# A change to a kernel

A Trainium2 kernel in raw Bass. Each change is traced through the code before it is run; then its result is given, and at the end why.

## The inputs

From the reference program:

~~~python
kernel_name = 'mk_decoder_postln_d1_seqx_r8_9a57c4'
~~~

The reference program's inputs, by name, type and shape:

~~~text
x: float32 [2, 256, 512]
ctx_4096: float32 [2, 512, 512]
L0_attn_ln_w: float32 [512]
L0_attn_ln_b: float32 [512]
L0_attn_Wq: float32 [512, 512]
L0_attn_Wk: float32 [128, 512]
L0_attn_Wv: float32 [128, 512]
L0_attn_Wo: float32 [512, 512]
L0_xattn_x1_scale: float32 [1]
L0_xattn_x1_zp: float32 [1]
L0_xattn_x2_scale: float32 [1]
L0_xattn_x2_zp: float32 [1]
L0_ffn_gate_qweight: int32 [64, 1376]
L0_ffn_gate_scales: float32 [4, 1376]
L0_ffn_gate_qzeros: int32 [4, 172]
L0_ffn_gate_g_idx: int32 [512]
L0_ffn_up_qweight: int32 [64, 1376]
L0_ffn_up_scales: float32 [4, 1376]
L0_ffn_up_qzeros: int32 [4, 172]
L0_ffn_up_g_idx: int32 [512]
L0_ffn_down_qweight: int32 [172, 512]
L0_ffn_down_scales: float32 [10, 512]
L0_ffn_down_qzeros: int32 [10, 64]
L0_ffn_down_g_idx: int32 [1376]
~~~

## The kernel

This version passes the check below. Parts that the changes do not touch are left out, as marked.

~~~python
from contextlib import ExitStack
import concourse.bass as bass
from concourse import mybir
F32, BF16, FP16, I32 = mybir.dt.float32, mybir.dt.bfloat16, mybir.dt.float16, mybir.dt.int32
ALU, ACT, AX = mybir.AluOpType, mybir.ActivationFunctionType, mybir.AxisListType
P = 128
B, S, D = 2, 256, 512
TILES = B * S // P
TPB = S // P
DC = D // P
HEADS, KV, DH = 32, 8, 16
REP = HEADS // KV
# ... lines 13 to 20 stand in the diff
KROWS = 4 * DH + 2
INTER = 1376
# ... lines 23 to 28 stand in the diff
PIECES = [(0, 512), (512, 512), (1024, INTER - 1024)]
def fwidth(j):
    return min(P, INTER - j * P)
# ... lines 32 to 43 left out
SLOTS = B * SETS * PAIRS
# ... lines 45 to 50 left out
FFN_FIRST, FFN_EARLY = 8, 8
FILL = (1, 1, 0, 2, 1, 1, 1, 1, 1, 2)
DOWN_EARLY = 1
# ... lines 54 to 56 left out
def make_plan():
    ctx = [("ctx_op", (b, part, k)) for b in range(B) for part in range(2) for k in range(4)]
    plan = [("const", 0), ("wsum", 0), ("ln1_stats", 0), ("ln1", 0), ("xqT", 0), ("xqT", 1), ("ln1_stats", 1),
            ("wscale", 0), ("ln1", 1)] + ctx[:3] + [("xqT", 2)] + ctx[3:4] + [("xqT", 3)] + ctx[4:10] + \
# ... lines 61 to 76 left out
        for kind, (s, q, pair) in maxima[first:last]:
# ... lines 78 to 87 left out
    gu, down = gather[:6 * 4], gather[6 * 4:]
# ... lines 89 to 92 left out
    ffn = [("ffn", (0, j)) for j in range(FC)]
    for z, step in spread(ffn[:FFN_EARLY], half + FFN_FIRST, SLOTS):
        extra[z].append(step)
    ffn = ffn[FFN_EARLY:]
# ... lines 97 to 103 left out
    for z in range(SLOTS):
# ... lines 105 to 111 left out
        if inner:
            plan += inner + values + st + e[:1] + ms + e[1:]
        else:
# ... lines 115 to 121 stand in the diff
        fill += [("down_mm", (0, u, c)) for c in range(3)] + [("down_out", (0, u))]
    for n, step in enumerate(post):
        plan += [step] + fill[:FILL[n]]
# ... lines 125 to 146 left out
def decoder_layer(nc, x, ctx, wT, woT, ln_w, ln_b, qscal, gidx, sc_all, zq_all, qg, qu, qd, cst, shifts, out):
    plan = make_plan()
    with ExitStack() as stack:
        def sb(name, shape, dt):
            return stack.enter_context(nc.sbuf_tensor(name, shape, dt))
        def sem(name):
            return stack.enter_context(nc.semaphore(name))
# ... lines 154 to 156 left out
        tmp = sb("tmp", [P, TPB, 2, D], F32)
        region_a = sb("region_a", [P, FC * 2 * S], F32)
        w_raw = region_a[:, 0:DC * WALL].rearrange("p (c n) -> p c n", c=DC)
        wo_raw = region_a[:, DC * WALL:DC * (WALL + D)].rearrange("p (c n) -> p c n", c=DC)
# ... lines 161 to 170 stand in the diff
        qk_stack = sb("qk_stack", [P, B, HEADS + KV, S], FP16)
        w_f32 = region_a[:, FC * 2 * S - 2 * D - 128:FC * 2 * S - 128].rearrange("p (a n) -> p a n", a=2)
        w_down = [region_a[:, FC * S + j * D:FC * S + (j + 1) * D] for j in range(DOWN_EARLY)] + \
# ... lines 174 to 182 left out
        w_up_flat = w_gu[:, 1, :, :].rearrange("p c n -> p (c n)")
        z_int = w_up_flat[:, 1536:1536 + INTER].bitcast(I32).rearrange("p (j i) -> p j i", j=8)
# ... lines 185 to 193 stand in the diff
        nib16 = sb("nib16", [P, 2, 512], BF16)
        s_rows = sb("s_rows", [P, INTER], BF16)
        z_rows = sb("z_rows", [P, INTER], BF16)
        trig = sb("trig", [P, 2, S], F32)
        trig_s = corr[:, :, :].rearrange("p b (a t) -> p b a t", a=2)
        rowT = sb("rowT", [P, DC, B * S], BF16)
        onehot = sb("onehot", [P, 19, P], BF16)
        ident = sb("ident", [P, P], F32)
# ... lines 202 to 208 left out
        small = sb("small", [P, 64], F32)
# ... lines 210 to 214 left out
        mrow = sb("mrow", [P, TPB, 2, SET], F32)
        mhalf = sb("mhalf", [P, TPB, 2, SET], FP16)
        recip = sb("recip", [P, 2, 2, PAIRS], F32)
        scal = sb("scal", [P, 4], F32)
        gate_act = trig
        rowcode = probs_flat[:, 2 * D:2 * D + 3 * P].rearrange("p (m r) -> p m r", m=3)
        zq = probs_flat[:, 2 * D + 3 * P:2 * D + 3 * P + INTER // 8].bitcast(I32)
        ones = probs_flat[:, 2 * D - P:2 * D]
        diag = probs_flat[:, 0:TILES * P].rearrange("p (u t) -> p u t", u=TILES)
        w_abs = probs_flat[:, DC * D:2 * DC * D].rearrange("p (c n) -> p c n", c=DC)
        def w_halves(m, c, piece):
# ... lines 226 to 231 stand in the diff
        half_neg = small[:, 1:2]
        top, mid, unmagic = small[:, 2:3], small[:, 3:4], small[:, 36:37]
# ... lines 234 to 237 left out
        wscale = small[:, 16:20]
        k_fold = small[:, 20:21]
        inv_s = small[:, 24:26]
# ... lines 241 to 250 stand in the diff
        pv_bank = stack.enter_context(nc.psum_tensor("pv_bank", [P, 512], F32))
        act_bank = stack.enter_context(nc.psum_tensor("act_bank", [P, 512], F32))
        in_x, in_w, in_wo = [sem(f"in_x{b}") for b in range(B)], sem("in_w"), sem("in_wo")
        in_gb, in_cst, in_s = sem("in_gb"), sem("in_cst"), sem("in_s")
        in_ctx, in_q, in_sc = [sem(f"in_ctx{b}") for b in range(B)], sem("in_q"), sem("in_sc")
        in_qd, in_trig = sem("in_qd"), sem("in_trig")
# ... lines 257 to 259 left out
        bank_full, bank_free = sem("bank_full"), sem("bank_free")
        abank_full, abank_done = sem("abank_full"), sem("abank_done")
        wsum_ready, wscale_ready, w_scaled = sem("wsum_ready"), sem("wscale_ready"), sem("w_scaled")
        w_ready = sem("w_ready")
        const_ready = sem("const_ready")
        var_ready, rstd_ready = sem("var_ready"), sem("rstd_ready")
# ... lines 266 to 274 stand in the diff
        probs_used = sem("probs_used")
        oT_ready, attn_ready = sem("oT_ready"), sem("attn_ready")
        high_w, low_w = sem("high_w"), sem("low_w")
        smax_ready, power_ready, x2_halved, x2_split = sem("smax_ready"), sem("power_ready"), sem("x2_halved"), sem("x2_split")
        s_powered = sem("s_powered")
        onehotT_ready, srows_ready = sem("onehotT_ready"), sem("srows_ready")
# ... lines 281 to 286 stand in the diff
        unpacked, nib_ready = sem("unpacked"), sem("nib_ready")
# ... lines 288 to 294 stand in the diff
        for kind, i in plan:
            if kind in ("st", "pre"):
# ... lines 297 to 299 left out
        for kind, i in plan:
# ... lines 301 to 307 left out
        def wait_taken(eng, item):
            eng.wait_ge(pair_free[item % 2], item // 2 + 1)
        def wait_exp(eng, n, part):
            wait_taken(eng, st_items["st", (n, part)])
# ... lines 312 to 314 left out
        for kind, i in plan:
# ... lines 316 to 319 left out
        def unit_size(unit):
            kind, i = unit
            return (P, PIECES[i[2]][1]) if kind == "gu" else (fwidth(i), D)
# ... lines 323 to 348 left out
        def _(sp):
            xt = x.rearrange("b (u p) d -> p (b u) d", p=P)
            sp.dma_start(state[:, 0:TPB, :], xt[:, 0:TPB, :]).then_inc(in_x[0], 16)
            sp.dma_start(gb[:, 0, :], ln_w.partition_broadcast(P)).then_inc(in_gb, 16)
            sp.dma_start(gb[:, 1, :], ln_b.partition_broadcast(P)).then_inc(in_gb, 16)
            sp.dma_start(ident[:, :], cst[:, 0:P]).then_inc(in_cst, 16)
# ... lines 355 to 360 stand in the diff
            sp.dma_start(is_gu, cst[:, 4 * P + 2 * S:4 * P + 2 * S + 2]).then_inc(in_s, 16)
            sp.dma_start(zq[96:P, :], zq_all).then_inc(in_sc, 16)
            sp.dma_start(rowcode[:, :, :], cst[:, P + 2 * S:4 * P + 2 * S]).then_inc(in_s, 16)
            halves = 0
            for kind, i in plan:
                if kind == "qk":
# ... lines 367 to 389 stand in the diff
                if kind == "rowscale" and i == B - 1:
                    sp.wait_ge(w_ready, 2)
                    sp.dma_start(s_f32[0:96, :], sc_all).then_inc(in_sc, 16)
                    sp.dma_start(packed[0], qg).then_inc(in_q, 16)
# ... lines 394 to 410 left out
        def _(pe):
# ... lines 412 to 425 left out
            for kind, i in plan:
# ... lines 427 to 434 left out
                if kind == "rowscale":
# ... lines 436 to 438 left out
                    for u in range(TPB):
                        last = pe.matmul(dve_bank[k][:, u * P:(u + 1) * P], ones[:, :], diag[:, TPB * b + u, :], start=True, stop=True)
                    last.then_inc(bank_full, 1)
                if kind == "qk":
                    b, c = i
# ... lines 444 to 469 stand in the diff
                    k = ring.fill(pe, bank_free)
                    for kc in range(DC):
                        last = pe.matmul(dve_bank[k][:, :], ones16[:, :], ctx_q[:, i, kc, :],
                                         start=(kc == 0), stop=(kc == DC - 1))
                    last.then_inc(bank_full, 1)
                if kind == "onehots":
# ... lines 476 to 478 left out
                    dst = act_bank[:, :].bitcast(BF16)
                    for n in range(n0, n1):
                        last = pe.transpose(dst[:, (n - n0) * P:(n - n0 + 1) * P], onehotT[:, n, :], ident16[:, :])
                    last.then_inc(abank_full, 1)
# ... lines 483 to 495 stand in the diff
                    aring.fill(pe, abank_done)
                    dst = act_bank[:, :].bitcast(FP16)
                    for q in range(TPB):
                        last = pe.transpose(dst[0:2 * SET, q * P:(q + 1) * P],
# ... lines 500 to 523 left out
                              start=False, stop=True).then_inc(pair_full, 1)
                if kind == "st":
# ... lines 526 to 540 stand in the diff
                    s, kc = n // TPB, n % TPB
                    b, g0 = s // SETS, (SET * (s % SETS)) // REP
# ... lines 543 to 596 left out
                if kind == "ffn":
# ... lines 598 to 608 left out
                    for m in range(2):
                        for c in range(DC):
                            high, low = (h[:, col:col + w] for h in w_halves(m, c, j // 4))
                            for n, (lhs, rhs) in enumerate(((high, x2_high), (high, x2_low), (low, x2_high))):
                                last = pe.matmul(dve_bank[k][0:w, m * S:(m + 1) * S], lhs, rhs[:, c, tokens],
                                                 start=(c == 0 and n == 0), stop=(c == DC - 1 and n == 2))
                    last.then_inc(bank_full, 1)
                if kind == "down_mm":
# ... lines 617 to 626 stand in the diff
                        else:
                            pe.wait_ge(down_free, u)
                    if cut == 0 and b > 0:
                        down_k = ring.fill(pe, bank_free)
# ... lines 631 to 638 stand in the diff
        def _(act):
            aring, pairs = Ring(1), Pairs()
# ... lines 641 to 646 left out
            def evacuate_rows(t):
                aring.take(act, abank_full)
                act.activation(rowT[:, :, t * P:(t + 1) * P],
                               act_bank[:, 0:D // 2].bitcast(BF16).rearrange("p (c t) -> p c t", c=DC),
                               ACT.Copy).then_inc(abank_done, 1)
            def cast(n):
                kk, nn = unit_size(units[n])
                act.wait_ge(unpacked, n + 1)
# ... lines 655 to 662 stand in the diff
                    for n, (a, e) in enumerate(((WQ, WK), (WK, WV), (WV, WALL))):
                        act.activation(w_abs[:, :, 0:e - a], w_raw[:, :, a:e], ACT.Abs,
                                       accum_out=wsum[:, n:n + 1]).then_inc(wsum_ready, 1)
                        act.wait_ge(wsum_ready, n + 1)
                    act.wait_ge(in_wo, 16)
# ... lines 668 to 679 stand in the diff
                if kind == "qk":
# ... lines 681 to 686 stand in the diff
                    act.wait_ge(vscale_ready, i // TPB + 1)
                    act.wait_ge(v_cleared, 1)
                    act.activation(v_rows[:, i, :, 0:DH], act_bank[:, 0:P].rearrange("p (g d) -> p g d", g=KV),
                                   ACT.Copy, scale=row_s[:, i, 1:2]).then_inc(abank_done, 1)
# ... lines 691 to 724 left out
                if kind == "pre":
                    n = units.index(i)
                    kk, nn = unit_size(i)
                    a = pairs.take(act)
                    if n >= 2:
                        wait_taken(act, st_items[units[n - 2]])
# ... lines 731 to 740 stand in the diff
                    if s >= 2:
                        act.wait_ge(m_stacked[s % 2], 32 * (s // 2))
                    act.activation(maxT[:, s % 2, :], act_bank[0:2 * SET, 0:S // 2].bitcast(FP16), ACT.Copy).then_inc(abank_done, 1)
                if kind == "st":
                    n, part = i
# ... lines 746 to 774 left out
                if kind == "x2_T":
# ... lines 776 to 779 left out
                    for u in range(TPB):
                        t = TPB * i + u
                        act.wait_ge(abank_done, taken["x2_T", i, u])
                        act.activation(x2_high[:, :, t * P:(t + 1) * P], tmp[:, u, 0, :].rearrange("p (c t) -> p c t", c=DC),
                                       ACT.Copy).then_inc(x2_halved, 1)
                if kind == "ffn":
                    b, j = i
                    n = b * FC + j
# ... lines 788 to 796 stand in the diff
            steps = [0]
            def done(ins):
# ... lines 799 to 809 stand in the diff
                    for t in [TPB * i[0] + i[1]] if kind == "down_out" else range(TPB * i, TPB * i + TPB):
                        n += 1
# ... lines 812 to 823 stand in the diff
                    done(pool.tensor_copy(f[:, 0, :], gix[:, :]))
                    gu_cols, d_cols = slice(0, 2 * DC), slice(2 * DC, 19)
# ... lines 826 to 828 left out
                    for cols, g in ((gu_cols, GU), (d_cols, GD)):
                        done(pool.tensor_scalar(f[:, 0, cols], f[:, 2, cols], 0.0, float(g - 1), ALU.max, ALU.min))
                    for k in range(19):
# ... lines 832 to 837 stand in the diff
                    pool.wait_ge(s_split, 2)
                    pool.tensor_tensor(s_rest[0:96, :], s_f32[0:96, :], s_part[0:96, :], ALU.subtract).then_inc(s_rest_ready, 1)
# ... lines 840 to 854 left out
        def _(dve):
            ring = Ring(2)
            steps, lns, scaled = [0], [0], [0]
            def link(*instructions):
                for ins in instructions:
                    steps[0] += 1
                    ins.then_inc(dve_step, 1)
                dve.wait_ge(dve_step, steps[0])
# ... lines 863 to 890 left out
            for kind, i in plan:
# ... lines 892 to 900 left out
                if kind == "wscale":
# ... lines 902 to 913 left out
                    dve.scalar_tensor_tensor(out=ss_off12, in0=ss_off1, scalar=float(D), in1=off2,
                                             op0=ALU.mult, op1=ALU.mult).then_inc(const_ready, 1)
                if kind == "weights":
                    for b in range(B):
                        link(*[dve.tensor_tensor(row_s[:, t, 1:2], row_s[:, t, 0:1], wmean[:, 2:3], ALU.mult)
# ... lines 919 to 929 stand in the diff
                    dve.tensor_scalar(wo_q[:, :, :], wo_q[:, :, :], 1.0, -1.0, ALU.min, ALU.max).then_inc(w_ready, 1)
# ... lines 931 to 933 left out
                if kind == "ln1":
# ... lines 935 to 951 left out
                    link(*[dve.tensor_scalar(diag[:, t, :], ident[:, :], row_s[:, t, 0:1], None, ALU.mult)
                           for u, t in enumerate(tiles)])
                    dve.sem_inc(diag_ready, 1)
# ... lines 955 to 961 stand in the diff
                if kind in ("qk", "qk_end"):
                    n = qk_steps.index(i) if kind == "qk" else len(qk_steps)
                    if kind == "qk":
# ... lines 965 to 968 left out
                        dve.scalar_tensor_tensor(out=rot, in0=dve_bank[k][:, :], scalar=fold,
                                                 in1=trig_s[:, b, :, :].rearrange("p a t -> p (a t)"),
                                                 op0=ALU.mult, op1=ALU.mult).then_inc(bank_free, 1)
# ... lines 972 to 979 stand in the diff
                            dve.wait_ge(halves_ready, n - 1)
# ... lines 981 to 1005 stand in the diff
                        dve.wait_ge(halves_ready, len(qk_steps))
                    k = ring.take(dve, bank_full)
                    dve.tensor_scalar(corr[:, b, :], dve_bank[k][:, :], ss_off1, ss_off12, ALU.mult, ALU.add).then_inc(bank_free, 1)
# ... lines 1009 to 1013 left out
                if kind == "split_end":
# ... lines 1015 to 1023 stand in the diff
                    k = ring.take(dve, bank_full)
                    dve.tensor_reduce(mrow[:, q, 0, 2 * pair:2 * pair + 2],
                                      dve_bank[k][:, :].rearrange("p (e k) -> p e k", e=2), AX.X, ALU.max).then_inc(bank_free, 1)
                if kind == "max_end":
                    s, q = i
# ... lines 1029 to 1035 stand in the diff
                    n = units.index((kind, i))
# ... lines 1037 to 1050 stand in the diff
                    if n + 2 < len(units):
                        unpack(n + 2)
# ... lines 1053 to 1117 left out
                if kind == "ffn":
                    b, j = i
                    n = b * FC + j
                    w = fwidth(j)
                    k = ring.take(dve, bank_full)
# ... lines 1123 to 1129 stand in the diff
                if kind == "down_out":
                    b, u = i
                    t = TPB * b + u
                    if b == 0:
                        dve.wait_ge(down_full, u + 1)
                        src, freed = pv_bank, down_free
# ... lines 1136 to 1142 stand in the diff
                    dve.sem_inc(out_ready, 1)
def kernel(**inputs):
# ... lines 1145 to 1150 left out
    part = np.arange(P)
# ... lines 1152 to 1178 left out
        row = part % 32 - r0
        code[m] = np.where((row >= 0) & (row < g), row, -1)
    gu_rows = (part[:, None] % 32 < 2 * GU).astype(np.float32)
    cst = np.concatenate([np.eye(P), cos, sin, np.broadcast_to(code.reshape(1, -1), (P, 3 * P)),
                          gu_rows, 1 - gu_rows], axis=1).astype(np.float32)
# ... lines 1184 to 1211 left out
~~~

## The check

Each version is built for the chip and then run in the instruction-level simulator with its race detector on. The run must end, and the outputs must be finite and agree with the reference within bounds. A version can fail by a data race, a semaphore race, a deadlock, NaN or inf, wrong values, a read of memory that it has not written, or a refusal by the build. The simulator fills memory that was never written with NaN and refuses most reads of bytes that still belong to an earlier tile. The race detector takes semaphore waits and drains, with what follows from them, as order. Queue order serves between TensorE's matmuls and transposes, except in the row-tile case below; on another engine it does not order a compute instruction's write after an earlier compute instruction's read, whatever the distance. It also counts as data races, when nothing orders them, two engines on one PSUM bank and 32-partition quadrant, reads included; two matmuls from different row tiles of one tiling mode into one bank and quadrant; and two Pool instructions in which different Q7 cores both read or both write the same 16 partitions, the cores being counted from each operand's start partition. A wait on an engine's compute instruction covers its earlier compute instructions. Most reads of SBUF or PSUM bytes last written under another tensor's name are refused, padding included.

## Change 1, to the kernel above

~~~diff
--- before.py
+++ after.py
@@ -13,8 +13,6 @@
 QKC = (HEADS + KV) * DH // P
 WQ, WK, WV = 0, HEADS * DH, (HEADS + KV) * DH
 WALL = (HEADS + 2 * KV) * DH
-HALF = P // 2
-QKW = P + HALF
 SET = 8
 SETS = HEADS // SET
 PAIRS = SET // 2
@@ -23,6 +21,7 @@
 FC = -(-INTER // P)
 GU, GD = D // P, INTER // P
 MAGIC = 12582912.0
+H_DOWN, H_UP = 2.0 ** -29, 2.0 ** 29
 QB = 127.0
 LN_EPS = 1e-5
 ACT_MIN = 1e-5
@@ -115,7 +114,7 @@
             plan += ms[:1] + st + e[:1] + ms[1:] + values + e[1:]
         if z in (8, 9):
             plan += [("ctx_sum", z - 8)]
-    plan += [("pv", SLOTS // 2 - 1), ("norm", B * SETS - 1)]
+    plan += [("pv", SLOTS // 2 - 1), ("norm", B * SETS - 1), ("last_high", 0)]
     post = post_steps(1)
     fill = ffn[:]
     for u in range(TPB):
@@ -161,10 +160,11 @@
         s_f32 = region_a[:, 0:INTER]
         s_rest = region_a[:, INTER:2 * INTER]
         s_part = region_a[:, 2 * INTER:2 * INTER + INTER // 2].bitcast(BF16)
-        hT = region_a[:, 0:FC * S].rearrange("p (j t) -> p j t", j=FC)
-        tern = sb("tern", [P, DC * (QKC * QKW + P)], BF16)
-        w_qk = tern[:, 0:DC * QKC * QKW].rearrange("p (k n) -> p k n", n=QKW)
-        w_v = tern[:, DC * QKC * QKW:DC * (QKC * QKW + P)].rearrange("p (c n) -> p c n", c=DC)
+        h_high, h_low = (region_a[:, n * FC * S // 2:(n + 1) * FC * S // 2].bitcast(FP16).rearrange("p (j t) -> p j t", j=FC)
+                         for n in range(2))
+        tern = sb("tern", [P, DC * (WALL + WV)], BF16)
+        w_q = tern[:, 0:DC * WALL].rearrange("p (c n) -> p c n", c=DC)
+        w_swap = tern[:, DC * WALL:DC * (WALL + WV)].rearrange("p (c n) -> p c n", c=DC)
         x2_high, x2_low = (tern[:, n * DC * B * S:(n + 1) * DC * B * S].bitcast(FP16).rearrange("p (c t) -> p c t", c=DC)
                            for n in range(2))
         wo_q = sb("wo_q", [P, DC, D], BF16)
@@ -185,9 +185,8 @@
         onehotT = w_up_flat[:, 3 * INTER - 19 * P // 2:3 * INTER].bitcast(BF16).rearrange("p (k r) -> p k r", k=19)
         ctx_raw = w_gu[:, 0, 0:3, :].rearrange("p c n -> p (c n)")[:, 0:B * DC * D].rearrange(
             "p (b c n) -> p b c n", b=B, c=DC)
-        w_turn = w_up_flat[:, 0:DC * QKC * P]
-        qk_halves = [m.bitcast(FP16).rearrange("p (c a t) -> p c a t", a=2, c=QKC)
-                     for m in (w_up_flat[:, 0:QKC * S], region_a[:, FC * 2 * S - QKC * S:])]
+        qk_halves = [m.bitcast(FP16).rearrange("p (c a t) -> p c a t", a=2, c=QKC + 1)
+                     for m in (w_up_flat[:, 0:(QKC + 1) * S], region_a[:, FC * 2 * S - (QKC + 1) * S:])]
         packed = [w_gu[:, m, DC - 1, :].bitcast(I32) for m in range(2)]
         packed_down = sb("packed_down", [P, 3, D], I32)
         nibbles = sb("nibbles", [P, 2, 512], I32)
@@ -226,6 +225,11 @@
             n0, nn = PIECES[piece]
             both = w_gu[:, m, c, n0:n0 + nn].bitcast(FP16)
             return both[:, 0:nn], both[:, nn:2 * nn]
+        def down_halves(j):
+            both = w_down[j][0:fwidth(j), :].bitcast(FP16)
+            return both[:, 0:D], both[:, D:2 * D]
+        def unit_halves(unit):
+            return w_halves(*unit[1]) if unit[0] == "gu" else down_halves(unit[1])
         def tmp16(u):
             return tmp[:, u, 0, 0:D // 2].bitcast(BF16)
         magic = small[:, 0:1]
@@ -241,10 +245,11 @@
         off1, off2, ss = small[:, 26:27], small[:, 27:28], small[:, 28:29]
         ss_off1, ss_off2, ss_off12 = small[:, 29:30], small[:, 30:31], small[:, 31:32]
         r_term = small[:, 32:36]
-        s_max, s_top = small[:, 41:42], small[:, 42:43]
-        s_bits = small[:, 43:46].bitcast(I32)
-        power = small[:, 46:48]
-        row_power, gate_half, gate_up_half = small[:, 48:49], small[:, 49:50], small[:, 50:51]
+        s_max, s_top = small[:, 41:42], small[:, 42:44]
+        s_bits = small[:, 44:50].bitcast(I32)
+        power = small[:, 54:58]
+        row_power, gate_half, out_scale = small[:, 58:59], small[:, 59:60], small[:, 60:61]
+        down_power = small[:, 61:62]
         is_gu = small[:, 52:54]
         st_bank = stack.enter_context(nc.psum_tensor("st_bank", [P, 4, 512], F32))
         dve_bank = [stack.enter_context(nc.psum_tensor(f"dve_bank{i}", [P, 512], F32)) for i in range(2)]
@@ -266,9 +271,8 @@
         norm_ready, scaled_ready = sem("norm_ready"), sem("scaled_ready")
         diag_ready, vscale_ready = sem("diag_ready"), sem("vscale_ready")
         rowq_ready = sem("rowq_ready")
-        halves_ready = sem("halves_ready")
-        scratch_ready = [[sem(f"scratch_ready{b}_{g}") for g in range(3)] for b in range(B)]
-        stack_ready = [[sem(f"stack_ready{b}_{g}") for g in range(2)] for b in range(B)]
+        halves_ready, stack_ready = sem("halves_ready"), [sem(f"stack_ready{b}") for b in range(B)]
+        scratch_ready = sem("scratch_ready")
         v_cleared, rows_cleared = sem("v_cleared"), sem("rows_cleared")
         ctx_step, ctx_ready = sem("ctx_step"), sem("ctx_ready")
         m_ready, m_stacked = sem("m_ready"), [sem(f"m_stacked{a}") for a in range(2)]
@@ -281,6 +285,7 @@
         x1_ready, x1_scaled, x1_rounded, x1_cast = sem("x1_ready"), sem("x1_scaled"), sem("x1_rounded"), sem("x1_cast")
         x2_ready = sem("x2_ready")
         tanh_ready, h_ready = sem("tanh_ready"), sem("h_ready")
+        h_halved, h_split = sem("h_halved"), sem("h_split")
         turned_ready, high_ready = sem("turned_ready"), sem("high_ready")
         s_split, s_rest_ready = sem("s_split"), sem("s_rest_ready")
         z_ints_ready, z_ready = sem("z_ints_ready"), sem("z_ready")
@@ -288,7 +293,7 @@
         centred_ready = sem("centred_ready")
         down_full, down_free = sem("down_full"), sem("down_free")
         out_ready, stored = sem("out_ready"), sem("stored")
-        scratch = nc.dram_tensor("qk_scratch", [B, QKC, 2, P, S], FP16, kind="Internal").ap()
+        scratch = nc.dram_tensor("qk_scratch", [B, QKC + 1, P, 2, S], FP16, kind="Internal").ap()
         units = gather_units()
         qk_steps = [i for kind, i in plan if kind == "qk"]
         st_items, n = {}, 0
@@ -355,6 +360,7 @@
             sp.dma_start(w_raw, wT).then_inc(in_w, 16)
             sp.dma_start(state[:, TPB:, :], xt[:, TPB:, :]).then_inc(in_x[1], 16)
             sp.dma_start(wo_raw, woT).then_inc(in_wo, 16)
+            sp.dma_start(trig[:, :, :], cst[:, P:P + 2 * S]).then_inc(in_trig, 16)
             sp.dma_start(scal[:, :], qscal).then_inc(in_s, 16)
             sp.dma_start(shift[:, :], shifts).then_inc(in_s, 16)
             sp.dma_start(gix[:, :], gidx).then_inc(in_s, 16)
@@ -367,23 +373,16 @@
                     b, c = i
                     halves += 1
                     sp.wait_ge(halves_ready, halves)
-                    part = 0 if c == QKC - 1 else 1 if c == 0 else 2
-                    sp.dma_start(scratch[b, c].rearrange("a p t -> p a t"), qk_halves[b][:, c, :, :]).then_inc(scratch_ready[b][part], 16)
-                    rows = [(r, qk_stack[DH * r:DH * (r + 1), b, :, :]) for r in range(4)]
-                    if c == 0:
-                        sp.wait_ge(scratch_ready[b][0], 16)
-                        for r, dst in rows:
-                            sp.dma_start(dst[:, HEADS:, :].rearrange("d j t -> d (j t)"),
-                                         scratch[b, QKC - 1, r % 2].rearrange("(d j) t -> d (j t)", d=DH)).then_inc(stack_ready[b][0], 16)
-                        sp.wait_ge(scratch_ready[b][1], 16)
-                        for r, dst in rows:
-                            sp.dma_start(dst[:, 0:SET, :].rearrange("d j t -> d (j t)"),
-                                         scratch[b, 0, r // 2].rearrange("(d j) t -> d (j t)", d=DH)).then_inc(stack_ready[b][0], 16)
-                    if c == QKC - 2:
-                        sp.wait_ge(scratch_ready[b][2], 16 * (QKC - 2))
-                        for r, dst in rows:
-                            sp.dma_start(dst[:, SET:HEADS, :].rearrange("d (c j) t -> d c (j t)", j=SET),
-                                         scratch[b, 1:QKC - 1, r // 2].rearrange("c (d j) t -> d c (j t)", d=DH)).then_inc(stack_ready[b][1], 16)
+                    n = 2 if c == QKC - 1 else 1
+                    sp.dma_start(scratch[b, c:c + n].rearrange("c p a t -> p c (a t)"),
+                                 qk_halves[b][:, c:c + n, :, :].rearrange("p c a t -> p c (a t)")).then_inc(scratch_ready, 16)
+                    if halves % QKC == 0:
+                        sp.wait_ge(scratch_ready, 16 * halves)
+                        for r, a, kc in ((0, 0, QKC - 1), (1, 0, QKC), (2, 1, QKC), (3, 1, QKC - 1)):
+                            dst = qk_stack[DH * r:DH * (r + 1), b, :, :]
+                            src = scratch[b, :, :, a, :].rearrange("c (j d) t -> d (c j) t", d=DH)
+                            sp.dma_start(dst[:, 0:HEADS, :], src[:, 0:HEADS, :]).then_inc(stack_ready[b], 16)
+                            sp.dma_start(dst[:, HEADS:, :], src[:, kc * KV:(kc + 1) * KV, :]).then_inc(stack_ready[b], 16)
                 if kind == "weights":
                     for b in range(B):
                         sp.dma_start(ctx_raw[:, b, :, :], ctx[:, b, :, :]).then_inc(in_ctx[b], 16)
@@ -444,26 +443,27 @@
                     pe.wait_ge(w_ready, 1)
                     pe.wait_ge(abank_done, taken["xqT", TPB * b + TPB - 1, TPB * b + TPB - 1])
                     k = ring.fill(pe, bank_free)
-                    for a in range(2):
+                    for a, w in enumerate((w_q, w_swap)):
                         for kc in range(DC):
-                            last = pe.matmul(dve_bank[k][:, a * S:(a + 1) * S], w_qk[:, kc * QKC + c, a * HALF:a * HALF + P],
+                            last = pe.matmul(dve_bank[k][:, a * S:(a + 1) * S], w[:, kc, c * P:(c + 1) * P],
                                              rowT[:, kc, b * S:(b + 1) * S], start=(kc == 0), stop=(kc == DC - 1))
                     last.then_inc(bank_full, 1)
                 if kind == "v":
                     aring.fill(pe, abank_done)
                     for kc in range(DC):
-                        last = pe.matmul(act_bank[:, 0:P], rowT[:, kc, i * P:(i + 1) * P], w_v[:, kc, :],
+                        last = pe.matmul(act_bank[:, 0:P], rowT[:, kc, i * P:(i + 1) * P], w_q[:, kc, WV:WALL],
                                          start=(kc == 0), stop=(kc == DC - 1))
                     last.then_inc(abank_full, 1)
                 if kind == "scale_power" and i == 1:
                     pe.wait_ge(smax_ready, 1)
                     k = ring.fill(pe, bank_free)
-                    pe.matmul(dve_bank[k][0:1, 0:2 * GU], s_max[0:2 * GU, :], ident[0:2 * GU, 0:2 * GU],
+                    groups = 2 * GU + GD
+                    pe.matmul(dve_bank[k][0:1, 0:groups], s_max[0:groups, :], ident[0:groups, 0:groups],
                               start=True, stop=True).then_inc(bank_full, 1)
                 if kind == "scale_power" and i == 2:
                     pe.wait_ge(smax_ready, 2)
                     k = ring.fill(pe, bank_free)
-                    pe.matmul(dve_bank[k][:, 0:2], ones[0:1, :], s_bits[0:1, 1:3].bitcast(F32),
+                    pe.matmul(dve_bank[k][:, 0:4], ones[0:1, :], s_bits[0:1, 2:6].bitcast(F32),
                               start=True, stop=True).then_inc(bank_full, 1)
                 if kind == "ctx_sum":
                     pe.wait_ge(ctx_ready, 2 * (i + 1))
@@ -483,13 +483,15 @@
                 if kind == "max":
                     s, q, pair = i
                     b, h0 = s // SETS, SET * (s % SETS)
-                    if q == 0 and pair == 0 and s % SETS < 2:
-                        pe.wait_ge(stack_ready[b][s % SETS], 16 * (8 if s % SETS == 0 else 4))
+                    if i == (0, 0, 0):
+                        pe.wait_ge(rows_cleared, 1)
+                    if i == (SETS * b, 0, 0):
+                        pe.wait_ge(stack_ready[b], 16 * 8)
                     k = ring.fill(pe, bank_free)
                     for e in range(2):
                         h = h0 + 2 * pair + e
-                        last = pe.matmul(dve_bank[k][:, e * S:(e + 1) * S], qk_stack[0:4 * DH, b, h, q * P:(q + 1) * P],
-                                         qk_stack[0:4 * DH, b, HEADS + h // REP, :], start=True, stop=True)
+                        last = pe.matmul(dve_bank[k][:, e * S:(e + 1) * S], qk_stack[:, b, h, q * P:(q + 1) * P],
+                                         qk_stack[:, b, HEADS + h // REP, :], start=True, stop=True)
                     last.then_inc(bank_full, 1)
                 if kind == "maxT":
                     pe.wait_ge(m_ready, TPB * (i + 1))
@@ -526,15 +528,13 @@
                     n, part = i
                     s, kc = n // TPB, n % TPB
                     b, h0 = s // SETS, SET * (s % SETS)
-                    if i == (0, 0):
-                        pe.wait_ge(rows_cleared, 1)
                     if kc == 0 and part == 0:
                         pe.wait_ge(m_stacked[s % 2], 32 * (s // 2 + 1))
                     a = pairs.fill(pe)
                     for e in range(2):
                         h = h0 + 2 * (2 * part + e)
-                        last = pe.matmul(st_bank[:, 2 * a + e, :], qk_stack[0:KROWS, b, HEADS + h // REP, kc * P:(kc + 1) * P],
-                                         qk_stack[0:KROWS, b, h:h + 2, :], start=True, stop=True)
+                        last = pe.matmul(st_bank[:, 2 * a + e, :], qk_stack[:, b, HEADS + h // REP, kc * P:(kc + 1) * P],
+                                         qk_stack[:, b, h:h + 2, :], start=True, stop=True)
                     last.then_inc(pair_full, 1)
                 if kind == "pv":
                     n = i
@@ -617,10 +617,9 @@
                     b, u, cut = i
                     j0, j1 = DOWN_CUTS[cut]
                     if u == 0:
-                        pe.wait_ge(h_ready, FC * b + j1)
+                        pe.wait_ge(h_split, FC * b + j1)
                         if b == 0:
-                            for j in range(j0, j1):
-                                wait_taken(pe, st_items["down", j])
+                            pe.wait_ge(low_w, len(units) - FC + j1)
                     if cut == 0 and b == 0:
                         if u == 0:
                             pe.wait_ge(oT_ready, B * SETS)
@@ -631,8 +630,11 @@
                     bank = dve_bank[down_k] if b > 0 else pv_bank
                     for j in range(j0, j1):
                         w = fwidth(j)
-                        last = pe.matmul(bank[:, :], hT[0:w, j, u * P:(u + 1) * P], w_down[j][0:w, :],
-                                         start=(j == 0), stop=(j == FC - 1))
+                        tokens = slice(u * P, (u + 1) * P)
+                        high, low = down_halves(j)
+                        for n, (lhs, rhs) in enumerate(((h_high, high), (h_high, low), (h_low, high))):
+                            last = pe.matmul(bank[:, :], lhs[0:w, j, tokens], rhs,
+                                             start=(j == 0 and n == 0), stop=(j == FC - 1 and n == 2))
                     if j1 == FC:
                         last.then_inc(bank_full if b > 0 else down_full, 1)
         @block.scalar
@@ -655,8 +657,13 @@
                 if n >= 2:
                     wait_taken(act, st_items[units[n - 2]])
                 act.activation(nib16[0:kk, n % 2, 0:nn], nibbles[0:kk, n % 2, 0:nn], ACT.Copy).then_inc(nib_ready, 1)
-            for j in range(SET):
-                act.dma_start(trig[j::SET, :, :].rearrange("d a t -> d (a t)"), cst[0:DH, P:P + 2 * S]).then_inc(in_trig, 16)
+            def high_part(n):
+                kk, nn = unit_size(units[n])
+                wait_taken(act, st_items[units[n]])
+                if units[n] == ("down", DOWN_EARLY):
+                    wait_exp(act, SLOTS // 2 // B - 1, 0)
+                    wait_exp(act, SLOTS // 2 // B - 1, 1)
+                act.activation(unit_halves(units[n])[0], w_f32[0:kk, n % 2, 0:nn], ACT.Copy).then_inc(high_w, 1)
             for kind, i in plan:
                 if kind == "wsum":
                     act.wait_ge(in_w, 16)
@@ -668,12 +675,9 @@
                     act.activation(w_abs[:, :, :], wo_raw, ACT.Abs, accum_out=wsum[:, 3:4]).then_inc(wsum_ready, 1)
                 if kind == "wscale":
                     act.wait_ge(wscale_ready, 1)
-                    turned = w_turn.rearrange("p (k c d j) -> p k c j d", k=DC, c=QKC, j=SET)
-                    raw = w_raw[:, :, 0:WV].rearrange("p k (c j d) -> p k c j d", c=QKC, j=SET)
-                    for kc in range(DC):
-                        act.activation(turned[:, kc, 0:QKC - 1, :, :], raw[:, kc, 0:QKC - 1, :, :], ACT.Copy, scale=wscale[:, 0:1])
-                    act.activation(turned[:, :, QKC - 1, :, :], raw[:, :, QKC - 1, :, :], ACT.Copy, scale=wscale[:, 1:2])
-                    act.activation(w_raw[:, :, WV:WALL], w_raw[:, :, WV:WALL], ACT.Copy, scale=wscale[:, 2:3]).then_inc(w_scaled, 1)
+                    for n, (a, e) in enumerate(((WQ, WK), (WK, WV), (WV, WALL))):
+                        last = act.activation(w_raw[:, :, a:e], w_raw[:, :, a:e], ACT.Copy, scale=wscale[:, n:n + 1])
+                    last.then_inc(w_scaled, 1)
                     act.activation(wo_raw, wo_raw, ACT.Copy, scale=wscale[:, 3:4]).then_inc(w_scaled, 1)
                 if kind == "xqT":
                     evacuate_rows(i)
@@ -681,6 +685,8 @@
                     b, c = i
                     n = qk_steps.index(i)
                     act.wait_ge(turned_ready, n + 1)
+                    if c == QKC - 1:
+                        act.activation(qk_halves[b][:, c + 1, 1, :], tmp[:, n % 2, 1, 0:S], ACT.Copy)
                     act.activation(qk_halves[b][:, c, 0, :], tmp[:, n % 2, 1, 0:S], ACT.Copy).then_inc(high_ready, 1)
                 if kind == "v":
                     aring.take(act, abank_full)
@@ -731,10 +737,10 @@
                     act.activation(nib16[0:kk, n % 2, 0:nn], st_bank[0:kk, 2 * a, 0:nn], ACT.Copy).then_inc(centred_ready, 1)
                     if n + 1 < len(units):
                         cast(n + 1)
-                    if n >= 1 and units[n - 1][0] == "gu":
-                        wait_taken(act, st_items[units[n - 1]])
-                        act.activation(w_halves(*units[n - 1][1])[0], w_f32[:, (n - 1) % 2, 0:unit_size(units[n - 1])[1]],
-                                       ACT.Copy).then_inc(high_w, 1)
+                    if n >= 1:
+                        high_part(n - 1)
+                if kind == "last_high":
+                    high_part(len(units) - 1)
                 if kind == "maxT":
                     s = i
                     aring.take(act, abank_full)
@@ -788,9 +794,11 @@
                     w = fwidth(j)
                     act.wait_ge(bank_full, ffn_items[i] + 1)
                     if n >= 2:
-                        act.wait_ge(h_ready, n - 1)
+                        act.wait_ge(h_split, n - 1)
                     act.activation(gate_act[0:w, n % 2, :], dve_bank[ffn_items[i] % 2][0:w, 0:S], ACT.Tanh,
                                    scale=gate_half[0:w, :]).then_inc(tanh_ready, 1)
+                    act.wait_ge(h_ready, n + 1)
+                    act.activation(h_high[0:w, j, :], gate_act[0:w, n % 2, :], ACT.Copy).then_inc(h_halved, 1)
         @block.gpsimd
         def _(pool):
             n = 0
@@ -799,11 +807,15 @@
                 steps[0] += 1
                 ins.then_inc(pool_step, 1)
                 pool.wait_ge(pool_step, steps[0])
+            def low_part(n):
+                kk, nn = unit_size(units[n])
+                high, low = unit_halves(units[n])
+                pool.wait_ge(high_w, n + 1)
+                pool.tensor_tensor(low, w_f32[0:kk, n % 2, 0:nn], high, ALU.subtract).then_inc(low_w, 1)
+                pool.wait_ge(low_w, n + 1)
             done(pool.memset(v_rows[:, :, :, :], 0.0))
             pool.memset(v_rows[:, :, :, DH:DH + 1], 1.0).then_inc(v_cleared, 1)
             pool.wait_ge(v_cleared, 1)
-            pool.memset(qk_stack[4 * DH:KROWS, :, HEADS:, :], -1.0).then_inc(rows_cleared, 1)
-            pool.wait_ge(rows_cleared, 1)
             pool.wait_ge(const_ready, 1)
             for kind, i in plan:
                 if kind in ("ln1_stats", "attn_proj", "ctx_mm", "down_out"):
@@ -812,12 +824,17 @@
                         pool.wait_ge(var_ready, n)
                         pool.tensor_tensor(rstd[:, t:t + 1], mv[:, t, 2:3], half_neg, ALU.pow).then_inc(rstd_ready, 1)
                         pool.wait_ge(rstd_ready, n)
-                if kind == "pre" and units.index(i) >= 1 and units[units.index(i) - 1][0] == "gu":
-                    k = units.index(i) - 1
-                    high, low = w_halves(*units[k][1])
-                    pool.wait_ge(high_w, k + 1)
-                    pool.tensor_tensor(low, w_f32[:, k % 2, 0:unit_size(units[k])[1]], high, ALU.subtract).then_inc(low_w, 1)
-                    pool.wait_ge(low_w, k + 1)
+                if kind == "pre" and units.index(i) >= 1:
+                    low_part(units.index(i) - 1)
+                if kind == "last_high":
+                    low_part(len(units) - 1)
+                if kind == "ffn":
+                    b, j = i
+                    n = b * FC + j
+                    w = fwidth(j)
+                    pool.wait_ge(h_halved, n + 1)
+                    pool.tensor_tensor(h_low[0:w, j, :], gate_act[0:w, n % 2, :], h_high[0:w, j, :], ALU.subtract).then_inc(h_split, 1)
+                    pool.wait_ge(h_split, n + 1)
                 if kind == "indices":
                     pool.wait_ge(in_s, 80)
                     f = gixf
@@ -832,6 +849,10 @@
                         done(pool.tensor_scalar(onehotT[:, k, :], rowcode[:, 0 if k < DC else 1 if k < 2 * DC else 2, :],
                                                 f[:, 0, k:k + 1], None, ALU.is_equal))
                     pool.sem_inc(onehotT_ready, 1)
+                    for b in range(B):
+                        done(pool.memset(qk_stack[4 * DH:P, b, :, :].rearrange("p h t -> p (h t)").bitcast(F32), 0.0))
+                    pool.memset(qk_stack[4 * DH:KROWS, :, HEADS:, :], -1.0).then_inc(rows_cleared, 1)
+                    pool.wait_ge(rows_cleared, 1)
                     done(pool.memset(s_rows[96:P, :].bitcast(F32), 0.0))
                     done(pool.memset(z_rows[0:96, :].bitcast(F32), 0.0))
                 if kind == "split":
@@ -919,11 +940,11 @@
                                for t in range(TPB * b, TPB * b + TPB)])
                         dve.sem_inc(vscale_ready, 1)
                     dve.wait_ge(w_scaled, 1)
-                    qk, raw_v = w_qk[:, :, 0:P], w_raw[:, :, WV:WALL]
-                    link(dve.tensor_scalar(qk, w_turn.rearrange("p (k n) -> p k n", n=P), MAGIC, MAGIC, ALU.add, ALU.subtract),
-                         dve.tensor_scalar(w_v, raw_v, MAGIC, MAGIC, ALU.add, ALU.subtract))
-                    link(dve.tensor_scalar(qk, qk, 1.0, -1.0, ALU.min, ALU.max), dve.tensor_scalar(w_v, w_v, 1.0, -1.0, ALU.min, ALU.max))
-                    link(dve.tensor_copy(w_qk[:, :, P:QKW], w_qk[:, :, 0:HALF]))
+                    link(dve.tensor_scalar(w_q, w_raw, MAGIC, MAGIC, ALU.add, ALU.subtract))
+                    link(dve.tensor_scalar(w_q, w_q, 1.0, -1.0, ALU.min, ALU.max))
+                    src = w_q[:, :, 0:WV].rearrange("p c (h a d) -> p c h a d", a=2, d=DH // 2)
+                    dst = w_swap.rearrange("p c (h a d) -> p c h a d", a=2, d=DH // 2)
+                    link(dve.tensor_copy(dst[:, :, :, 0, :], src[:, :, :, 1, :]), dve.tensor_copy(dst[:, :, :, 1, :], src[:, :, :, 0, :]))
                     dve.sem_inc(w_ready, 1)
                     dve.wait_ge(w_scaled, 2)
                     link(dve.tensor_scalar(wo_q[:, :, :], wo_raw, MAGIC, MAGIC, ALU.add, ALU.subtract))
@@ -955,7 +976,7 @@
                 if kind == "rowscale":
                     b = i
                     k = ring.take(dve, bank_full)
-                    dve.wait_ge(in_trig, 16 * SET)
+                    dve.wait_ge(in_trig, 16)
                     link(dve.tensor_tensor(trig_s[:, b, 0, :], trig[:, 0, :], dve_bank[k][:, 0:S], ALU.mult),
                          dve.tensor_tensor(trig_s[:, b, 1, :], trig[:, 1, :], dve_bank[k][:, 0:S], ALU.mult))
                     dve.sem_inc(bank_free, 1)
@@ -972,8 +993,14 @@
                     if n >= 1:
                         b, c = qk_steps[n - 1]
                         dve.wait_ge(high_ready, n)
-                        dve.tensor_tensor(qk_halves[b][:, c, 1, :], tmp[:, (n - 1) % 2, 1, 0:S], qk_halves[b][:, c, 0, :],
-                                          ALU.subtract).then_inc(halves_ready, 1)
+                        low = [dve.tensor_tensor(qk_halves[b][:, c, 1, :], tmp[:, (n - 1) % 2, 1, 0:S], qk_halves[b][:, c, 0, :],
+                                                 ALU.subtract)]
+                        if c == QKC - 1:
+                            low.append(dve.tensor_tensor(qk_halves[b][:, c + 1, 0, :], tmp[:, (n - 1) % 2, 1, 0:S],
+                                                         qk_halves[b][:, c, 0, :], ALU.subtract))
+                        for ins in low[:-1]:
+                            link(ins)
+                        low[-1].then_inc(halves_ready, 1)
                     if kind == "qk":
                         dve.wait_ge(bank_free, ring.n)
                         if n >= 2:
@@ -981,25 +1008,29 @@
                         dve.tensor_tensor(tmp[:, n % 2, 1, 0:S], rot[:, 0:S], rot[:, S:2 * S], ALU.add).then_inc(turned_ready, 1)
                 if kind == "scale_power" and i == 0:
                     dve.wait_ge(in_sc, 32)
-                    dve.tensor_reduce(s_max[0:2 * GU, :], s_f32[0:2 * GU, :], AX.X, ALU.max,
+                    dve.tensor_reduce(s_max[0:2 * GU + GD, :], s_f32[0:2 * GU + GD, :], AX.X, ALU.max,
                                       apply_absolute_value=True).then_inc(smax_ready, 1)
                 if kind == "scale_power" and i == 1:
                     k = ring.take(dve, bank_full)
-                    dve.tensor_reduce(s_top[0:1, :], dve_bank[k][0:1, 0:2 * GU], AX.X, ALU.max).then_inc(bank_free, 1)
+                    link(dve.tensor_reduce(s_top[0:1, 0:1], dve_bank[k][0:1, 0:2 * GU], AX.X, ALU.max))
+                    dve.tensor_reduce(s_top[0:1, 1:2], dve_bank[k][0:1, 2 * GU:2 * GU + GD], AX.X, ALU.max).then_inc(bank_free, 1)
                     dve.wait_ge(bank_free, ring.n)
                     link(dve.tensor_scalar(s_top[0:1, :], s_top[0:1, :], 2.0 ** -50, None, ALU.max))
-                    link(dve.tensor_scalar(s_bits[0:1, 0:1], s_top[0:1, :].bitcast(I32), 23, None, ALU.logical_shift_right))
-                    link(dve.tensor_scalar(s_bits[0:1, 1:2], s_bits[0:1, 0:1], -1, 262, ALU.mult, ALU.add),
-                         dve.tensor_scalar(s_bits[0:1, 2:3], s_bits[0:1, 0:1], -8, None, ALU.add))
-                    dve.tensor_scalar(s_bits[0:1, 1:3], s_bits[0:1, 1:3], 23, None, ALU.logical_shift_left).then_inc(smax_ready, 1)
+                    link(dve.tensor_scalar(s_bits[0:1, 0:2], s_top[0:1, :].bitcast(I32), 23, None, ALU.logical_shift_right))
+                    link(dve.tensor_scalar(s_bits[0:1, 2:4], s_bits[0:1, 0:2], -1, 262, ALU.mult, ALU.add),
+                         dve.tensor_scalar(s_bits[0:1, 4:6], s_bits[0:1, 0:2], -8, None, ALU.add))
+                    dve.tensor_scalar(s_bits[0:1, 2:6], s_bits[0:1, 2:6], 23, None, ALU.logical_shift_left).then_inc(smax_ready, 1)
                 if kind == "scale_power" and i == 2:
                     k = ring.take(dve, bank_full)
-                    dve.tensor_copy(power, dve_bank[k][:, 0:2]).then_inc(bank_free, 1)
+                    dve.tensor_copy(power, dve_bank[k][:, 0:4]).then_inc(bank_free, 1)
                     dve.wait_ge(bank_free, ring.n)
-                    dve.scalar_tensor_tensor(out=row_power, in0=is_gu[:, 0:1], scalar=power[:, 0:1], in1=is_gu[:, 1:2],
+                    link(dve.tensor_tensor(down_power, is_gu[:, 1:2], power[:, 1:2], ALU.mult))
+                    dve.scalar_tensor_tensor(out=row_power, in0=is_gu[:, 0:1], scalar=power[:, 0:1], in1=down_power,
                                              op0=ALU.mult, op1=ALU.add).then_inc(power_ready, 1)
-                    link(dve.tensor_scalar(gate_half, power[:, 1:2], 0.5, None, ALU.mult))
-                    link(dve.tensor_tensor(gate_up_half, gate_half, power[:, 1:2], ALU.mult))
+                    link(dve.tensor_scalar(gate_half, power[:, 2:3], 0.5, None, ALU.mult),
+                         dve.scalar_tensor_tensor(out=out_scale, in0=power[:, 2:3], scalar=H_UP, in1=power[:, 2:3],
+                                                  op0=ALU.mult, op1=ALU.mult))
+                    link(dve.tensor_tensor(out_scale, out_scale, power[:, 3:4], ALU.mult))
                 if kind == "ctx_sum":
                     b = i
                     if b == 0:
@@ -1015,9 +1046,7 @@
                     dve.wait_ge(in_q, 32)
                     unpack(0)
                     unpack(1)
-                    for b in range(B):
-                        for g, count in enumerate((1, 1, QKC - 2)):
-                            dve.wait_ge(scratch_ready[b][g], 16 * count)
+                    dve.wait_ge(scratch_ready, 16 * QKC * B)
                     dve.wait_ge(abank_done, taken["onehots", 2, 2])
                 if kind == "max":
                     s, q, pair = i
@@ -1029,7 +1058,7 @@
                     dve.wait_ge(bank_free, ring.n)
                     if s >= 1:
                         dve.wait_ge(abank_done, taken["maxT", s - 1, s - 1])
-                    link(dve.tensor_tensor(mhalf[:, q, 0, :], mrow[:, q, 0, :], mrow[:, q, 0, :], ALU.max))
+                    link(dve.tensor_copy(mhalf[:, q, 0, :], mrow[:, q, 0, :]))
                     dve.tensor_tensor(mhalf[:, q, 1, :], mrow[:, q, 0, :], mhalf[:, q, 0, :], ALU.subtract).then_inc(m_ready, 1)
                     dve.wait_ge(m_ready, TPB * s + q + 1)
                 if kind in ("gu", "down"):
@@ -1037,14 +1066,11 @@
                     kk, nn = unit_size(units[n])
                     if i == (0, 0, 0):
                         dve.wait_ge(ctx_ready, 2 * B)
-                    dst = w_f32[:, n % 2, 0:nn] if kind == "gu" else w_down[i][0:kk, :]
-                    if kind == "down" and i == DOWN_EARLY:
-                        wait_exp(dve, SLOTS // 2 // B - 1, 0)
-                        wait_exp(dve, SLOTS // 2 // B - 1, 1)
+                    dst = w_f32[0:kk, n % 2, 0:nn]
                     item = st_items[kind, i]
                     a = item % 2
                     dve.wait_ge(centred_ready, n + 1)
-                    if kind == "gu" and n >= 2:
+                    if n >= 2:
                         dve.wait_ge(low_w, n - 1)
                     dve.tensor_tensor(dst, nib16[0:kk, n % 2, 0:nn], st_bank[0:kk, 2 * a + 1, 0:nn],
                                       ALU.mult).then_inc(pair_free[a], 1)
@@ -1123,7 +1149,7 @@
                     dve.wait_ge(tanh_ready, n + 1)
                     g = gate_act[0:w, n % 2, :]
                     link(dve.scalar_tensor_tensor(out=g, in0=g, scalar=1.0, in1=dve_bank[k][0:w, 0:S], op0=ALU.add, op1=ALU.mult))
-                    link(dve.scalar_tensor_tensor(out=hT[0:w, j, :], in0=g, scalar=gate_up_half[0:w, :], in1=dve_bank[k][0:w, S:2 * S],
+                    link(dve.scalar_tensor_tensor(out=g, in0=g, scalar=0.5 * H_DOWN, in1=dve_bank[k][0:w, S:2 * S],
                                                   op0=ALU.mult, op1=ALU.mult))
                     dve.sem_inc(h_ready, 1)
                     dve.sem_inc(bank_free, 1)
@@ -1136,7 +1162,8 @@
                     else:
                         src, freed = dve_bank[ring.take(dve, bank_full)], bank_free
                     row = state[:, t, :].rearrange("p (i v) -> p v i", v=8)
-                    dve.tensor_tensor(row, row, src[:, :].rearrange("p (v i) -> p v i", v=8), ALU.add).then_inc(freed, 1)
+                    dve.scalar_tensor_tensor(out=row, in0=src[:, :].rearrange("p (v i) -> p v i", v=8), scalar=out_scale, in1=row,
+                                             op0=ALU.mult, op1=ALU.add).then_inc(freed, 1)
                     dve.wait_ge(freed, u + 1 if b == 0 else ring.n)
                     statistics([t])
                     normalise([t])
~~~

### Trace

1. Inventory, in diff order.
 - Constants: HALF and QKW go, H_DOWN and H_UP come; plan gains `("last_high", 0)`.
 - `h_high`/`h_low` replace `hT`; `tern` becomes `w_q` plus `w_swap`; `qk_halves` gets QKC+1 chunks; `down_halves`, `unit_halves` are new.
 - `small` columns are re-dealt; `scratch_ready` becomes one semaphore and `stack_ready` one per batch; `h_halved`, `h_split` are new; `scratch` is reshaped.
 - SP: one trig load, new scratch stores, eight stack loads per batch.
 - PE: qk, v, scale_power, max, st and down_mm operands change.
 - ACT: `high_part` for every unit, plain weight scaling, a copy after `h_ready`.
 - Pool: `low_part`, the h_low subtraction, the -1.0 memset moved to "indices", behind new zero memsets of `qk_stack`.
 - DVE: weight rounding and swap, second key chunk, two powers, `w_f32` for down units, `out_scale`.

2. Sizes. QKC = 640/128 = 5, WALL = 768, WV = 640, FC = 11, GD = 10. `tern` is 4·1408 = 5632 bf16, 11264 bytes against 8704; growth is 2560 bytes per partition. The two x2 views need 4096 elements and fit. Some allocations are left out, so the total cannot be formed.

3. Overlays. `region_a` has 5632 floats. h_high is 0:1408, h_low 1408:2816, `w_down[0]` 2816:3328, `w_f32` 4480:5504: disjoint. `qk_halves[1]` is 4096:5632 and overlaps `wo_raw` (3072:5120). Can ACT write it while DVE still reads `wo_raw`? The rounding into `wo_q` is inside `link`, before any qk step, and ACT waits `turned_ready`. `qk_halves[0]` is w_up_flat 0:1536, and `z_int` starts at exactly 1536.

4. Weights. ACT scales `w_raw` in place; its Abs reads were waited through `wsum_ready` and `wscale_ready`. DVE rounds to `w_q` under link, clamps under link, then copies halves of 8 columns per head into `w_swap`. Views are partition plus (4, 40, 8), at most three free dims. v reads columns 640:768, which is V.

5. Rotation. Chunk columns now run head-major, (j d), so trig must repeat every 16 partitions. The load takes all 128 rows of cst. The lines building cos and sin are left out; they are concatenated with `np.eye(P)`, so they have 128 rows. Their content for rows 16 up is not printed.

6. Key chunk. At c = 4 ACT writes chunk 5 part 1 (high), then chunk 4 part 0 with `high_ready`. DVE makes chunk 4 part 1 and chunk 5 part 0 (low); the first is linked, the last increments `halves_ready`. SP stores `c:c+2`, so all six chunks get written. Loads: r0 takes Q high, chunk 4 part 0 (K high); r1 Q high, chunk 5 part 0 (low); r2 Q low, chunk 5 part 1 (high); r3 Q low, chunk 4 part 1 (low). All four products appear once. "c (j d) t -> d (c j) t" has j stride 8192 and c stride 65536 = 8·8192, so it merges.

7. Can shared `scratch_ready` pass early? The Trainium skill's page on DMA warns that DMAs in flight on one semaphore can fill each other's count. Here `16 * halves` is waited at halves 5 and 10, equal to everything issued (80, 160), and the sixth store is issued only after the first wait. DVE's wait is for 160, the whole total. Batch contiguity of the qk steps stands in left-out plan lines. `stack_ready[b]` gets 8·16 = 128 and PE waits 128.

8. Full 128-row matmuls on `qk_stack`. Rows 64:128 are zeroed for both batches, each under `done`, then rows 64:66 of the key heads become -1 with `rows_cleared`; PE waits that at the first max. In max, query rows 64:66 must be zero or the product gains -m. The m rows for set s are loaded only after its maxT, hence after max of s; set s+1 uses other heads. Rows 66:128 stay zero for st. NaN from unwritten rows is closed by the memset and that wait.

9. Unit pipeline. `w_f32[n % 2]` is rewritten after `low_w >= n - 1`, i.e. units up to n-2 finished by Pool, which followed `high_w`. Does ACT's new wait on unit n-1 at "pre" n hang? `cast(n + 1)` just before it already waits for an unpack that DVE issues after unit n-1's multiply. For the final pre without a cast, every earlier down unit is done in plan order. The exp-7 wait at unit ("down", 1) was formerly DVE's, ahead of that same unpack, so ACT already depended on it; moving it adds no cycle.

10. Those writes land in the `w_down` views, whose later slots are behind the exp waits (n = 32/2/2 - 1 = 7, last of batch 0). Pool's low halves follow by `high_w`. Last unit: `last_high` finishes unit 34 before post. PE waits `low_w >= 24 + j1`, 35 at the end.

11. FFN. ACT tanh n, DVE two linked in-place ops, `h_ready`, ACT copy, Pool subtract, `h_split`. Reuse of gate slot n%2 waits `h_split >= n - 1`, so Pool and, before it, ACT and DVE are done with n-2. Batch 1 overwrites h_high: ACT first waits `bank_full` of a PE ffn step that follows batch 0's down_mm, and that wait covers earlier PE work. FILL sums to 11 = 3 ffn + 8 down steps. ACT waiting on DVE's same step is no cycle: of ACT, DVE needs only `tanh_ready`, already sent.

12. Powers. groups = 18, rows 0:18 of `s_f32` loaded full width (the padding of the down rows is made on unseen lines). s_top is columns 42:44, s_bits 44:50, is_gu 52:54, power 54:58, then 58 to 61: no overlap. Exponents 262-e and e-8 are reciprocal: 2^(135-e) and 2^(e-135). The largest scales become 256 to 512, weights at most a few thousand, safe in fp16. gate·up near 2^33 times 2^-29 is near 2^4 to 2^5, with room below 65504. `out_scale` = p_gu²·2^29·p_down undoes it; the 0.5 is in the h factor.

13. Down matmul: three fp16 products, start at j = 0, n = 0, stop at j = 10, n = 2, in one bank. The last j uses 96 rows, all written. `down_out` has one PSUM input, an SBUF state input and an SBUF pointer scalar, which VectorE allows.

14. Weighing. No printed line leaves a fault. What remains is unseen: the cos/sin rows, the sum of SBUF, batch order of qk. The riskiest new access is PE reading all 128 rows of `qk_stack`, closed by `pe.wait_ge(rows_cleared, 1)`. The forecast is that it passes; wrong values would be the likeliest alternative.

Verdict before the run: it passes the check (chance of passing: 82 in 100).

### Result

The version deadlocked.

~~~text
DeadlockException: Deadlock detected!
simulate(): machine quiescent with 19 timeline(s) still parked — deadlock:
  core 0 I-136: parked on SemWait { wait: SyncWait { sync_type: semaphore, id: 177, ant_name: Some("out_ready"), wait_mode: sem_ge_imm, wait_value: Some(1), wait_reg: None }, receive_overhead_ns: 0 }
  core 0 I-1409: parked on SemWait { wait: SyncWait { sync_type: semaphore, id: 165, ant_name: Some("h_split"), wait_mode: sem_ge_imm, wait_value: Some(11), wait_reg: None }, receive_overhead_ns: 12 }
  core 0 I-2443: parked on SemWait { wait: SyncWait { sync_type: semaphore, id: 157, ant_name: Some("x1_ready"), wait_mode: sem_ge_imm, wait_value: Some(3), wait_reg: None }, receive_overhead_ns: 8 }
  core 0 I-2762: parked on SemWait { wait: SyncWait { sync_type: semaphore, id: 128, ant_name: Some("rstd_ready"), wait_mode: sem_ge_imm, wait_value: Some(10), wait_reg: None }, receive_overhead_ns: 8 }
[cut]
~~~

## Trying a fix

The fourth printed wait, `rstd_ready` >= 10, fits Pool's own `pool.wait_ge(rstd_ready, n)`. Pool's `n` is a running count: `n = 0` once, then `n += 1` per tile. The new Pool ffn branch assigns `n = b * FC + j` to that name. By then eight tiles are counted: four of ln1, two each of batch 0's attn_proj and ctx_mm. ffn (0, 9) leaves 9, so the first attn_proj tile of batch 1, likely placed next, counts 10. Its `pow` raises `rstd_ready` only to 9, and Pool waits for 10. ffn (0, 10) then never raises `h_split` to PE's 11; ACT's `x1_ready` 3 and SP's `out_ready` 1 follow. The message is cut there. The repair must leave the count untouched; renaming the branch's index does this in one place.

~~~diff
--- before.py
+++ after.py
@@ -831,9 +831,9 @@
                 if kind == "ffn":
                     b, j = i
-                    n = b * FC + j
+                    m = b * FC + j
                     w = fwidth(j)
-                    pool.wait_ge(h_halved, n + 1)
-                    pool.tensor_tensor(h_low[0:w, j, :], gate_act[0:w, n % 2, :], h_high[0:w, j, :], ALU.subtract).then_inc(h_split, 1)
-                    pool.wait_ge(h_split, n + 1)
+                    pool.wait_ge(h_halved, m + 1)
+                    pool.tensor_tensor(h_low[0:w, j, :], gate_act[0:w, m % 2, :], h_high[0:w, j, :], ALU.subtract).then_inc(h_split, 1)
+                    pool.wait_ge(h_split, m + 1)
                 if kind == "indices":
                     pool.wait_ge(in_s, 80)
~~~

With its own index `m`, the ffn branch leaves `n` at 8, so batch 1's attn_proj tiles wait for 9 and 10, which their own `pow` instructions supply. Later ffn steps of batch 1 cannot disturb the down_out counts either. No semaphore, space or order is added. What remains is whatever the stop hid: the down matmuls, `out_scale` and batch 1's overwrite of `h_high` have not yet been checked to the end. Chance of passing: 86 in 100.

The patched version passed the check.

The run confirms the cause, in the simulator only; the patched version was not run on a chip. The rename cures the fault: the ffn branch no longer touches the handshake count, and no wait, overlap or part of the change is given up. The place of batch 1's attention projection after ffn (0, 9), and the eight tiles counted before it, rest on left-out plan lines; the line that waits for `x1_ready` is left out too, so ACT as its engine is inferred. No other printed place in the Pool block needs the same mending.

## Why change 1 failed

The rule comes from the code: a wait value must not exceed the increments that can precede it. Before the change, no printed branch of Pool's plan loop assigned `n` apart from the handshake itself, so each `pool.wait_ge(rstd_ready, n)` asked for exactly the increments made so far. A chip would hang too, since no instruction supplies the missing increment.

The trace in hindsight. Step 11 went wrong. It followed "ACT copy, Pool subtract, `h_split`" without asking what else in the Pool block uses the branch's `n`. It never mentions that block's `n = 0`, a context line of the diff, or its `n += 1`, printed in the kernel listing.

A count alone showed a deadlock, whatever the order in the left-out `post_steps`. Four kinds, two batches and two tiles give 16 handshakes in all. After batch 1's ffn with j = 10, n = 1·11 + 10 = 21, so the first `down_out` of batch 1 would wait for `var_ready` at 22. The run stopped earlier.

Step 9's check for cycles covered the unit pipeline only, and step 14's "No printed line leaves a fault" is false. `low_part(n)` is harmless, since its `n` is a parameter.

To carry over. When a branch is added to an engine's loop over the plan, check every name it assigns against counters that live across iterations of that block, and recount the wait values built from them up to the last trip.
